# A change to a kernel

A Trainium2 kernel in raw Bass. Each change is traced through the code before it is run; then its result is given, and at the end why.

## The inputs

The reference program's inputs, by name, type and shape:

~~~text
L0_attn_x: float32 [16, 1024, 256]
L0_attn_W_ret: float32 [256, 256]
L0_attn_b_ret: float32 [256]
L0_attn_ln1_scale: float32 [256]
L0_attn_ln1_bias: float32 [256]
L0_attn_W1: float32 [256, 1024]
L0_attn_b1: float32 [1024]
L0_attn_W2: float32 [1024, 256]
L0_attn_b2: float32 [256]
L0_attn_ln2_scale: float32 [256]
L0_attn_ln2_bias: float32 [256]
L0_ffn_W_fc: float32 [1024, 256]
L0_ffn_ln_w: float32 [1024]
L0_ffn_ln_b: float32 [1024]
L0_ffn_W_proj: float32 [256, 1024]
~~~

## The kernel

This version passes the check below.

~~~python
from contextlib import ExitStack
import concourse.bass as bass
from concourse import mybir
F32 = mybir.dt.float32
F16 = mybir.dt.float16
U32 = mybir.dt.uint32
ALU = mybir.AluOpType
ACT = mybir.ActivationFunctionType
AX_X = mybir.AxisListType.X
P = 128
H = 256
F = 1024
KC = H // P
FC = F // P
TILES = 4
TOK = TILES * P
HALF = 512
NG = 4
LAG = 2
LAG2 = 3
EARLY1 = 1
EARLY = 2
SQ = 3
NORM_SCALE = 2.0 ** 10
PART_SCALE = 2.0 ** 14
GATE_SCALE = 2.0 ** 6
EPS = 1e-5
class Step:
    def __init__(self, pair, offset):
        self.pair, self.offset = pair, offset
    def shift(self, n):
        return Step(self.pair, self.offset + n)
    @property
    def parity(self):
        return self.offset % 2
    def value(self, per, n):
        return self.pair * (2 * per) + (self.offset * per + n)
def preln_retention_ffn_ternary_kernel(nc, x, W_ret, b_ret, ln1_scale, ln1_bias, W1, b1, W2, b2,
                                       ln2_scale, ln2_bias, W_fc, ln_w, ln_b, W_proj, out):
    B, S, _ = x.shape
    BLOCKS = B * S // TOK
    assert S == 2 * TOK and BLOCKS % 2 == 0
    x_flat = x.rearrange("b s d -> (b s) d")
    out_flat = out.rearrange("b s d -> (b s) d")
    with ExitStack() as ctx:
        def sb(name, shape, dt=F32):
            return ctx.enter_context(nc.sbuf_tensor(name, shape, dt))
        def sem(name):
            return ctx.enter_context(nc.semaphore(name))
        wret_hi, wret_lo = sb("wret_hi", [P, KC, H], F16), sb("wret_lo", [P, KC, H], F16)
        w1_hi, w1_lo = sb("w1_hi", [P, KC, F], F16), sb("w1_lo", [P, KC, F], F16)
        w2_hi, w2_lo = sb("w2_hi", [P, FC, H], F16), sb("w2_lo", [P, FC, H], F16)
        qfc = sb("qfc", [P, KC, F], F16)
        qproj = sb("qproj", [P, FC, H], F16)
        wret_raw, w1_raw = sb("wret_raw", [P, KC, H]), sb("w1_raw", [P, KC, F])
        wfc_raw, wproj_raw = sb("wfc_raw", [P, FC, H]), sb("wproj_raw", [P, KC, F])
        bret_col, s1_col, bias1_col = sb("bret_col", [P, KC]), sb("s1_col", [P, KC]), sb("bias1_col", [P, KC])
        b1_col, lnw_col, lnb_col = sb("b1_col", [P, FC]), sb("lnw_col", [P, FC]), sb("lnb_col", [P, FC])
        s1_row, hbias_row, b2_row = sb("s1_row", [P, H]), sb("hbias_row", [P, H]), sb("b2_row", [P, H])
        s2_row, bias2_row = sb("s2_row", [P, H]), sb("bias2_row", [P, H])
        cs_row, bp_row = sb("cs_row", [P, H]), sb("bp_row", [P, H])
        gate_col = sb("gate_col", [P, FC])
        ident, ones = sb("ident", [P, P]), sb("ones", [P, P])
        halves = sb("halves", [P, TOK])
        expo = sb("expo", [P, TILES])
        abs_sum = sb("abs_sum", [P, 2])
        thr, nthr = sb("thr", [P, 2]), sb("nthr", [P, 2])
        peak, peak_all = sb("peak", [P, 5]), sb("peak_all", [P, 5])
        pow2, ipow2 = sb("pow2", [P, 5]), sb("ipow2", [P, 5])
        part_inv = sb("part_inv", [P, 5])
        w1_peak, w1_inv = sb("w1_peak", [P, KC]), sb("w1_inv", [P, KC])
        ret_scale, w1_scale, w2_scale, gate_back = (sb(n, [P, 1]) for n in
                                                    ("ret_scale", "w1_scale", "w2_scale", "gate_back"))
        x_in, x_bias = sb("x_in", [P, 2, TILES, H]), sb("x_bias", [P, 2, TILES, H])
        x0, hs, xhat = sb("x0", [P, TILES, H]), sb("hs", [P, TILES, H]), sb("xhat", [P, TILES, H])
        h_res = sb("h_res", [P, 2, TILES, H])
        z = sb("z", [P, TILES, H])
        x1, x2 = sb("x1", [P, 2, TILES, H]), sb("x2", [P, TILES, H])
        g2 = sb("g2", [P, FC, TOK])
        square = sb("square", [P, SQ, TOK])
        g_sum = sb("g_sum", [P, 2, TOK])
        y = sb("y", [P, 2, TILES, H])
        x0T_hi, x0T_lo = sb("x0T_hi", [P, KC, TOK], F16), sb("x0T_lo", [P, KC, TOK], F16)
        xhT_hi, xhT_lo = sb("xhT_hi", [P, KC, TOK], F16), sb("xhT_lo", [P, KC, TOK], F16)
        x2T_hi, x2T_lo = sb("x2T_hi", [P, KC, TOK], F16), sb("x2T_lo", [P, KC, TOK], F16)
        tanh, ret = sb("tanh", [P, KC, TOK]), sb("ret", [P, 2, KC, TOK])
        g1T_hi, g1T_lo = sb("g1T_hi", [P, FC, TOK], F16), sb("g1T_lo", [P, FC, TOK], F16)
        g2T_hi, g2T_lo = sb("g2T_hi", [P, FC, TOK], F16), sb("g2T_lo", [P, FC, TOK], F16)
        def over(buffer, pattern, **sizes):
            return buffer[:].rearrange(pattern, **sizes)
        scratch = [g2[:, 4 * n:4 * n + 4].rearrange("p c n -> p (c n)") for n in range(2)]
        qproj_f = over(y, "p s t n -> p (s t) n")
        w2_raw = over(x1, "p s t n -> p (s t) n")
        lhs_bc = [buffer[:].bitcast(F32).rearrange("p c (e n) -> p (c e) n", n=P)[:, 0:FC] for buffer in (g2T_hi, g2T_lo)]
        LN = ("x", "h", "z", "1")
        bn = {n: sb(f"bn_{n}", [P, TILES, 6]) for n in LN}
        mv = {n: sb(f"mv_{n}", [P, TILES, 2]) for n in LN}
        neg_mean = {n: sb(f"neg_mean_{n}", [P, TILES]) for n in LN}
        var_eps = {n: sb(f"var_eps_{n}", [P, TILES]) for n in LN + ("g",)}
        rstd = {n: sb(f"rstd_{n}", [P, TILES]) for n in LN + ("g",)}
        g_back = sb("g_back", [P, TILES])
        neg_mean_g, mean_sq, mean2 = (sb(n, [P, TILES]) for n in ("neg_mean_g", "mean_sq", "mean2"))
        acc = [ctx.enter_context(nc.psum_tensor(f"acc{j}", [P, 2, H], F32)) for j in range(2)]
        ring = [ctx.enter_context(nc.psum_tensor(f"ring{j}", [P, HALF], F32)) for j in range(NG)]
        front = [ctx.enter_context(nc.psum_tensor(f"front{j}", [P, HALF], F32)) for j in range(2)]
        w_loaded, q_loaded, v_loaded = sem("w_loaded"), sem("q_loaded"), sem("v_loaded")
        pool_setup, dve_setup, act_setup, pe_setup = (sem(n) for n in
                                                      ("pool_setup", "dve_setup", "act_setup", "pe_setup"))
        x_loaded, y_stored = [sem("x_loaded0"), sem("x_loaded1")], [sem("y_stored0"), sem("y_stored1")]
        bn_done = {n: sem(f"bn_done_{n}") for n in LN}
        mv_done = {n: sem(f"mv_done_{n}") for n in LN}
        st_ready = {n: sem(f"st_ready_{n}") for n in LN + ("g",)}
        rs_done = {n: sem(f"rs_done_{n}") for n in LN + ("g",)}
        x0_ready, xbias_ready = sem("x0_ready"), sem("xbias_ready")
        x0_transposed, x0_hi, x0_lo = sem("x0_transposed"), sem("x0_hi"), sem("x0_lo")
        gates_ready, tanh_ready, scan_ready = sem("gates_ready"), sem("tanh_ready"), sem("scan_ready")
        ret_back, hs_ready = sem("ret_back"), sem("hs_ready")
        xhat_ready, hmul_done, hres_ready = sem("xhat_ready"), sem("hmul_done"), sem("hres_ready")
        xh_transposed, xh_hi, xh_lo = sem("xh_transposed"), sem("xh_hi"), sem("xh_lo")
        up1, gelu1, g1_hi, g1_lo = sem("up1"), sem("gelu1"), sem("g1_hi"), sem("g1_lo")
        down1, z_ready = sem("down1"), sem("z_ready")
        zn_done, zmul_done, x1_ready = sem("zn_done"), sem("zmul_done"), sem("x1_ready")
        x2_ready, x1b_ready, gback_ready = sem("x2_ready"), sem("x1b_ready"), sem("gback_ready")
        x2_transposed, x2_hi, x2_lo = sem("x2_transposed"), sem("x2_hi"), sem("x2_lo")
        up2, gelu2 = sem("up2"), sem("gelu2")
        g2_hi, g2_lo, squared = sem("g2_hi"), sem("g2_lo"), sem("squared")
        g_added, sq_added = sem("g_added"), sem("sq_added")
        g_totals, g_means, g_diff = sem("g_totals"), sem("g_means"), sem("g_diff")
        down2, centred, y_ready = sem("down2"), sem("centred"), sem("y_ready")
        block = ctx.enter_context(nc.Block())
        def steps(engine, step, first, between=None):
            for k in range(-2, first):
                if k == 1 and between:
                    between()
                step(Step(0, k))
            last = BLOCKS - 2
            with engine.Fori(0, (last - first) // 2) as pair:
                step(Step(pair, first), middle=True)
                step(Step(pair, first + 1), middle=True)
            for k in range(last, BLOCKS + 2):
                step(Step(0, k))
        def wait_alone(engine, past, past_value, semaphore, value):
            if not isinstance(value, int):
                engine.compute_val(value)
            engine.wait_ge(past, past_value)
            engine.wait_ge(semaphore, value)
        def runs(k, middle, shift):
            return middle or 0 <= k.offset + shift < BLOCKS
        def add_chunk(engine, b, n, c, src, slots, done, added):
            engine.wait_ge(done, b.value(FC, c + 1))
            if c > 1:
                engine.wait_ge(added, b.value(FC - 1, c - 1))
            engine.tensor_tensor(g_sum[:, n], src[:, 0] if c == 1 else g_sum[:, n], src[:, c % slots], ALU.add)\
                .then_inc(added, 1)
        def half_pairs(b):
            return b.pair + b.offset // 2
        @block.sync
        def _(sp):
            def load(k):
                sp.dma_start(x_in[:, k.parity], x_flat[bass.ts(k.value(1, 0), TOK), :]
                             .rearrange("(t p) d -> p t d", p=P)).then_inc(x_loaded[k.parity], 16)
            load(Step(0, 0))
            for dst, src in ((w1_raw, W1), (w2_raw, W2), (wret_raw, W_ret)):
                sp.dma_start(dst[:], src.rearrange("(c p) d -> p c d", p=P)).then_inc(w_loaded, 16)
            load(Step(0, 1))
            for dst, src in ((wfc_raw, W_fc), (wproj_raw, W_proj)):
                sp.dma_start(dst[:], src.rearrange("(c p) d -> p c d", p=P)).then_inc(q_loaded, 16)
            def step(k, middle=False):
                if runs(k, middle, 3) and runs(k, middle, 1):
                    sp.wait_ge(xbias_ready, k.shift(1).value(1, 1))
                    load(k.shift(3))
                if runs(k, middle, -2):
                    b = k.shift(-2)
                    sp.wait_ge(y_ready, b.value(1, 1))
                    sp.dma_start(out_flat[bass.ts(b.value(1, 0), TOK), :].rearrange("(t p) d -> p t d", p=P),
                                 y[:, b.parity]).then_inc(y_stored[b.parity], 16)
            for k in range(-1, 3):
                step(Step(0, k))
            with sp.Fori(0, (BLOCKS - 3 - 3) // 2) as pair:
                step(Step(pair, 3), middle=True)
                step(Step(pair, 4), middle=True)
            for k in range(BLOCKS - 3, BLOCKS + 2):
                step(Step(0, k))
            for s in y_stored:
                sp.wait_ge(s, 16 * BLOCKS // 2)
        @block.gpsimd
        def _(pool):
            pool.memset(ident[:], 0.0).then_inc(pool_setup, 1)
            pool.memset(ones[:], 1.0).then_inc(pool_setup, 1)
            pool.memset(halves[:], 0.5).then_inc(pool_setup, 1)
            pool.memset(expo[:], -0.5).then_inc(pool_setup, 1)
            pool.wait_ge(pool_setup, 4)
            pool.affine_select(out=ident[:], in_=ident[:], compare_op=ALU.not_equal, fill=1.0,
                               base=0, pattern=[[-1, P]], channel_multiplier=1).then_inc(pool_setup, 1)
            pool.wait_ge(dve_setup, PEAKS)
            pool.partition_all_reduce(peak_all[:], peak[:], P, bass.bass_isa.ReduceOp.max)\
                .then_inc(pool_setup, 1)
            pool.wait_ge(dve_setup, SCALES)
            def inverse_root(n, b):
                pool.wait_ge(st_ready[n], b.value(1, 1))
                pool.tensor_tensor(rstd[n][:], var_eps[n][:], expo[:], ALU.pow).then_inc(rs_done[n], 1)
                wait_alone(pool, pool_setup, 6, rs_done[n], b.value(1, 1))
            def normalise(dst, src, n, done):
                for t in range(TILES):
                    last = pool.tensor_scalar(dst[:, t], src[:, t], neg_mean[n][:, t:t + 1],
                                              rstd[n][:, t:t + 1], ALU.add, ALU.mult)
                last.then_inc(done, 1)
            def over_tiles(row):
                return row[:, None, :].to_broadcast([P, TILES, H])
            def step(k, middle=False):
                if runs(k, middle, -2):
                    b = k.shift(-2)
                    inverse_root("g", b)
                    pool.tensor_scalar(g_back[:], rstd["g"][:], gate_back[:, 0:1], None, ALU.mult)\
                        .then_inc(gback_ready, 1)
                if runs(k, middle, -1):
                    b = k.shift(-1)
                    inverse_root("1", b)
                    normalise(x2, x1[:, b.parity], "1", x2_ready)
                    pool.wait_ge(x2_ready, b.value(1, 1))
                    if not middle and b.offset == 0:
                        pool.wait_ge(dve_setup, SETUP_END)
                    pool.tensor_tensor(x1[:, b.parity], x1[:, b.parity], over_tiles(bp_row), ALU.add)\
                        .then_inc(x1b_ready, 1)
                if runs(k, middle, 1):
                    b = k.shift(1)
                    if not middle and b.offset == 0:
                        pool.wait_ge(x_loaded[0], 16)
                    pool.tensor_tensor(x_bias[:, b.parity], x_in[:, b.parity], over_tiles(bias2_row), ALU.add)\
                        .then_inc(xbias_ready, 1)
                    inverse_root("h", b)
                    normalise(xhat, hs, "h", xhat_ready)
                    pool.wait_ge(xhat_ready, b.value(1, 1))
                    pool.tensor_tensor(h_res[:, b.parity], xhat[:], over_tiles(s1_row), ALU.mult)\
                        .then_inc(hmul_done, 1)
                    pool.wait_ge(hmul_done, b.value(1, 1))
                    pool.tensor_tensor(h_res[:, b.parity], h_res[:, b.parity], over_tiles(hbias_row), ALU.add)\
                        .then_inc(hres_ready, 1)
                if runs(k, middle, 2):
                    b = k.shift(2)
                    inverse_root("x", b)
                    normalise(x0, x_in[:, b.parity], "x", x0_ready)
                if runs(k, middle, -1):
                    for c in range(1, FC):
                        add_chunk(pool, k.shift(-1), 1, c, square, SQ, squared, sq_added)
                if runs(k, middle, 0):
                    inverse_root("z", k)
                    normalise(x1[:, k.parity], z, "z", zn_done)
                    pool.wait_ge(zn_done, k.value(1, 1))
                    pool.tensor_tensor(x1[:, k.parity], x1[:, k.parity], over_tiles(s2_row), ALU.mult)\
                        .then_inc(zmul_done, 1)
                    pool.wait_ge(zmul_done, k.value(1, 1))
                    pool.tensor_tensor(x1[:, k.parity], x1[:, k.parity], x_bias[:, k.parity], ALU.add)\
                        .then_inc(x1_ready, 1)
            steps(pool, step, 2)
        @block.scalar
        def _(act):
            cols = ((s1_col, ln1_scale), (bias1_col, ln1_bias), (b1_col, b1), (lnw_col, ln_w), (lnb_col, ln_b),
                    (bret_col, b_ret))
            rows = ((s1_row, ln1_scale), (hbias_row, ln1_bias), (b2_row, b2), (s2_row, ln2_scale),
                    (bias2_row, ln2_bias))
            for dst, src in cols:
                with nc.allow_non_contiguous_dma("a few hundred elements, once"):
                    act.dma_start(dst[:], src.rearrange("(c p) -> p c", p=P)).then_inc(v_loaded, 16)
            for dst, src in rows:
                act.dma_start(dst[:], src.partition_broadcast(P)).then_inc(v_loaded, 16)
            act.wait_ge(w_loaded, 16 * 3)
            act.wait_ge(dve_setup, SCALES)
            act.activation(wret_hi[:], wret_raw[:], ACT.Copy, scale=part_inv[:, 0:1]).then_inc(act_setup, 1)
            for kc in range(KC):
                act.activation(w1_hi[:, kc], w1_raw[:, kc], ACT.Copy, scale=w1_inv[:, kc:kc + 1])\
                    .then_inc(act_setup, 1)
            act.activation(w2_hi[:], w2_raw, ACT.Copy, scale=part_inv[:, 2:3]).then_inc(act_setup, 1)
            act.wait_ge(q_loaded, 16 * 2)
            for n, raw in enumerate((wfc_raw, wproj_raw)):
                act.activation(scratch[n], raw[:].rearrange("p c d -> p (c d)"), ACT.Abs,
                               accum_out=abs_sum[:, n:n + 1]).then_inc(act_setup, 1)
            def high_parts(b, dst, transposed, done):
                for m in range(KC):
                    act.wait_ge(transposed, b.value(KC, m + 1))
                    act.activation(dst[:, m], front[m][:], ACT.Copy).then_inc(done, 1)
            def gelu_second(b, c):
                act.wait_ge(up2, b.value(FC, c + 1))
                act.activation(g2[:, c], ring[c % NG][:], ACT.Gelu, scale=1.0 / NORM_SCALE).then_inc(gelu2, 1)
            def gelu_and_high(k, c):
                g = ring[c % NG]
                act.wait_ge(up1, k.value(FC, c + 1))
                act.activation(g[:], g[:], ACT.Gelu_apprx_tanh, bias=b1_col[:, c:c + 1],
                               scale=w1_scale[:, 0:1]).then_inc(gelu1, 1)
                act.wait_ge(gelu1, k.value(FC, c + 1))
                act.activation(g1T_hi[:, c], g[:], ACT.Copy, scale=part_inv[:, 4:5]).then_inc(g1_hi, 1)
            def step(k, middle=False):
                for c in range(FC):
                    if runs(k, middle, 0):
                        gelu_and_high(k, c)
                    if c == X0T_AT and runs(k, middle, 1):
                        high_parts(k.shift(1), x0T_hi, x0_transposed, x0_hi)
                    if c == GATES_AT and runs(k, middle, 1):
                        for m in range(KC):
                            act.wait_ge(gates_ready, k.shift(1).value(KC, m + 1))
                            act.activation(tanh[:, m], front[m][:], ACT.Tanh, bias=bret_col[:, m:m + 1],
                                           scale=ret_scale[:, 0:1]).then_inc(tanh_ready, 1)
                    if c == X2T_AT and runs(k, middle, -1):
                        high_parts(k.shift(-1), x2T_hi, x2_transposed, x2_hi)
                if runs(k, middle, -1):
                    gelu_second(k.shift(-1), 0)
                for c in range(FC):
                    if runs(k, middle, -1):
                        b = k.shift(-1)
                        if c + 1 < FC:
                            gelu_second(b, c + 1)
                        act.wait_ge(gelu2, b.value(FC, c + 1))
                        act.activation(g2T_hi[:, c], g2[:, c], ACT.Copy, scale=gate_col[:, c:c + 1])\
                            .then_inc(g2_hi, 1)
                        if c >= SQ:
                            act.wait_ge(sq_added, b.value(FC - 1, max(c - SQ, 1)))
                        act.activation(square[:, c % SQ], g2[:, c], ACT.Square).then_inc(squared, 1)
                    if c == XHAT_AT and runs(k, middle, 1):
                        high_parts(k.shift(1), xhT_hi, xh_transposed, xh_hi)
            steps(act, step, 2)
        @block.vector
        def _(dve):
            count = [0]
            def link(instruction):
                count[0] += 1
                instruction.then_inc(dve_setup, 1)
                dve.wait_ge(dve_setup, count[0])
            def largest(n, src):
                link(dve.tensor_reduce(out=peak[:, n:n + 1], in_=src, axis=AX_X, op=ALU.max,
                                       apply_absolute_value=True))
            dve.wait_ge(v_loaded, 16 * 11)
            dve.wait_ge(w_loaded, 16 * 3)
            link(dve.tensor_reduce(out=w1_peak[:], in_=w1_raw[:], axis=AX_X, op=ALU.max,
                                   apply_absolute_value=True))
            link(dve.tensor_tensor(w1_peak[:], w1_peak[:], s1_col[:], ALU.mult))
            dve.wait_ge(pe_setup, PE_BIAS)
            link(dve.tensor_tensor(b1_col[:], front[0][:, 0:FC], b1_col[:], ALU.add))
            for n, src in enumerate((wret_raw[:].rearrange("p c n -> p (c n)"), w1_peak[:],
                                     w2_raw.rearrange("p c n -> p (c n)"), lnw_col[:], b1_col[:])):
                largest(n, src)
            assert count[0] == PEAKS
            dve.wait_ge(pool_setup, 6)
            link(dve.scalar_tensor_tensor(peak_all[:, 4:5], peak_all[:, 1:2], float(H), peak_all[:, 4:5],
                                          ALU.mult, ALU.add))
            link(dve.tensor_scalar(peak_all[:], peak_all[:], 2.0 ** -60, None, ALU.max))
            link(dve.tensor_single_scalar(pow2[:].bitcast(U32), peak_all[:].bitcast(U32), 0x7F800000,
                                          ALU.bitwise_and))
            link(dve.reciprocal(ipow2[:], pow2[:]))
            link(dve.tensor_scalar(part_inv[:], ipow2[:], PART_SCALE, None, ALU.mult))
            link(dve.tensor_scalar(w1_inv[:], s1_col[:], part_inv[:, 1:2], None, ALU.mult))
            link(dve.tensor_scalar(ret_scale[:], pow2[:, 0:1], 0.5 / (NORM_SCALE * PART_SCALE), None, ALU.mult))
            link(dve.tensor_scalar(w1_scale[:], pow2[:, 1:2], 1.0 / (NORM_SCALE * PART_SCALE), None, ALU.mult))
            link(dve.tensor_scalar(w2_scale[:], pow2[:, 2:3], pow2[:, 4:5], None, ALU.mult))
            link(dve.tensor_scalar(w2_scale[:], w2_scale[:], PART_SCALE ** -2, None, ALU.mult))
            link(dve.tensor_scalar(gate_back[:], pow2[:, 3:4], 1.0 / GATE_SCALE, None, ALU.mult))
            link(dve.tensor_scalar(gate_col[:], lnw_col[:], ipow2[:, 3:4], GATE_SCALE, ALU.mult, ALU.mult))
            link(dve.tensor_scalar(bret_col[:], bret_col[:], 0.5, None, ALU.mult))
            link(dve.tensor_scalar(s1_row[:], s1_row[:], 1.0 / NORM_SCALE, None, ALU.mult))
            link(dve.tensor_tensor(hbias_row[:], hbias_row[:], b2_row[:], ALU.add))
            assert count[0] == SCALES
            dve.wait_ge(act_setup, 1)
            link(dve.scalar_tensor_tensor(wret_lo[:], wret_raw[:], part_inv[:, 0:1], wret_hi[:],
                                          ALU.mult, ALU.subtract))
            for kc in range(KC):
                dve.wait_ge(act_setup, 2 + kc)
                link(dve.scalar_tensor_tensor(w1_lo[:, kc], w1_raw[:, kc], w1_inv[:, kc:kc + 1], w1_hi[:, kc],
                                              ALU.mult, ALU.subtract))
            dve.wait_ge(act_setup, 2 + KC)
            link(dve.scalar_tensor_tensor(w2_lo[:], w2_raw, part_inv[:, 2:3], w2_hi[:], ALU.mult, ALU.subtract))
            assert count[0] == PARTS
            def ternary():
                dve.wait_ge(pe_setup, PE_SUMS)
                link(dve.tensor_scalar(thr[:], ring[0][:, 0:2], 0.5 / (H * F), 0.5e-6, ALU.mult, ALU.add))
                link(dve.tensor_scalar(nthr[:], thr[:], -1.0, None, ALU.mult))
                for n, raw in enumerate((wfc_raw, wproj_raw)):
                    flat = raw[:].rearrange("p c d -> p (c d)")
                    link(dve.tensor_scalar(scratch[n], flat, nthr[:, n:n + 1], None, ALU.is_lt))
                    link(dve.scalar_tensor_tensor(flat, flat, thr[:, n:n + 1], scratch[n],
                                                  ALU.is_gt, ALU.subtract))
                assert count[0] == TERNARY
                for c in range(FC):
                    link(dve.tensor_scalar(lhs_bc[0][:, c], ones[:], gate_col[:, c:c + 1], None, ALU.mult))
                    link(dve.tensor_scalar(lhs_bc[1][:, c], ones[:], lnb_col[:, c:c + 1], None, ALU.mult))
                assert count[0] == TERNARY + 2 * FC
            def ternary_back():
                for n in range(4):
                    dve.wait_ge(pe_setup, PE_SUMS + n + 1)
                    kc, c0 = n // 2, 4 * (n % 2)
                    link(dve.tensor_copy(qfc[:, kc, c0 * P:(c0 + 4) * P], ring[n][:]))
                for n in range(4):
                    dve.wait_ge(pe_setup, PE_SUMS + 4 + n + 1)
                    link(dve.tensor_copy(qproj[:, 2 * n:2 * n + 2].rearrange("p c d -> p (c d)"), ring[n][:]))
                    link(dve.tensor_copy(qproj_f[:, 2 * n:2 * n + 2].rearrange("p c d -> p (c d)"), ring[n][:]))
                assert count[0] == BACK
                dve.wait_ge(pe_setup, PE_ROWS)
                link(dve.tensor_copy(cs_row[:], acc[0][:, 0]))
                link(dve.tensor_copy(bp_row[:], acc[1][:, 0]))
                assert count[0] == SETUP_END
            def statistics(n, b, src, var_scale, eps):
                for t in range(TILES):
                    last = dve.bn_stats(bn[n][:, t], src[:, t])
                last.then_inc(bn_done[n], 1)
                wait_alone(dve, dve_setup, PARTS, bn_done[n], b.value(1, 1))
                for t in range(TILES):
                    last = dve.bn_aggr(mv[n][:, t], bn[n][:, t])
                last.then_inc(mv_done[n], 1)
                dve.wait_ge(mv_done[n], b.value(1, 1))
                dve.tensor_scalar(neg_mean[n][:], mv[n][:, :, 0], -1.0, None, ALU.mult)
                dve.tensor_scalar(var_eps[n][:], mv[n][:, :, 1], var_scale, eps, ALU.mult, ALU.add)\
                    .then_inc(st_ready[n], 1)
            def low_parts(b, dst_hi, dst_lo, hi_done, lo_done):
                for m in range(KC):
                    dve.wait_ge(hi_done, b.value(KC, m + 1))
                    dve.tensor_tensor(dst_lo[:, m], front[m][:], dst_hi[:, m], ALU.subtract).then_inc(lo_done, 1)
            def finish(b, middle):
                dve.wait_ge(g_totals, b.value(1, 1))
                dve.tensor_scalar(neg_mean_g[:], front[0][:, 0:TILES], -1.0 / F, None, ALU.mult).then_inc(g_means, 1)
                dve.tensor_scalar(mean_sq[:], front[0][:, TILES:2 * TILES], 1.0 / F, EPS, ALU.mult, ALU.add)\
                    .then_inc(g_means, 1)
                dve.wait_ge(g_means, b.value(3, 1))
                dve.tensor_tensor(mean2[:], neg_mean_g[:], neg_mean_g[:], ALU.mult).then_inc(g_means, 1)
                dve.wait_ge(g_means, b.value(3, 3))
                dve.tensor_tensor(mean2[:], mean_sq[:], mean2[:], ALU.subtract).then_inc(g_diff, 1)
                dve.wait_ge(g_diff, b.value(1, 1))
                dve.tensor_scalar(var_eps["g"][:], mean2[:], EPS, None, ALU.max).then_inc(st_ready["g"], 1)
                if middle or b.offset >= 2:
                    dve.wait_ge(y_stored[b.parity], half_pairs(b) * 16)
                dve.wait_ge(down2, b.value(1, 1))
                for t in range(TILES):
                    last = dve.scalar_tensor_tensor(y[:, b.parity, t], cs_row[:], neg_mean_g[:, t:t + 1],
                                                    acc[t // 2][:, t % 2], ALU.mult, ALU.add)
                last.then_inc(centred, 1)
            def finish_out(b):
                dve.wait_ge(gback_ready, b.value(1, 1))
                dve.wait_ge(x1b_ready, b.value(1, 1))
                dve.wait_ge(centred, b.value(1, 1))
                for t in range(TILES):
                    last = dve.scalar_tensor_tensor(y[:, b.parity, t], y[:, b.parity, t], g_back[:, t:t + 1],
                                                    x1[:, b.parity, t], ALU.mult, ALU.add)
                last.then_inc(y_ready, 1)
            def step(k, middle=False):
                if runs(k, middle, -2):
                    finish(k.shift(-2), middle)
                for c in range(FC):
                    if runs(k, middle, 0):
                        dve.wait_ge(g1_hi, k.value(FC, c + 1))
                        dve.scalar_tensor_tensor(g1T_lo[:, c], ring[c % NG][:], part_inv[:, 4:5], g1T_hi[:, c],
                                                 ALU.mult, ALU.subtract).then_inc(g1_lo, 1)
                    if c == FINISH_AT and runs(k, middle, -2):
                        finish_out(k.shift(-2))
                    if c == X0T_AT and runs(k, middle, 1):
                        low_parts(k.shift(1), x0T_hi, x0T_lo, x0_hi, x0_lo)
                    if c == GATES_AT and runs(k, middle, 1):
                        b = k.shift(1)
                        for m in range(KC):
                            dve.wait_ge(tanh_ready, b.value(KC, m + 1))
                            first = b.parity == 0
                            dve.tensor_tensor_scan(ret[:, b.parity, m], halves[:], tanh[:, m],
                                                   -2.0 if first else ret[:, 0, m, TOK - 1:TOK],
                                                   ALU.mult, ALU.add).then_inc(scan_ready, 1)
                    if c == STAT1_AT and runs(k, middle, -1):
                        b = k.shift(-1)
                        dve.wait_ge(x1_ready, b.value(1, 1))
                        statistics("1", b, x1[:, b.parity], NORM_SCALE ** -2, EPS * NORM_SCALE ** -2)
                    if c == RET_AT and runs(k, middle, 1):
                        b = k.shift(1)
                        for j in range(2):
                            dve.wait_ge(ret_back, b.value(2, j + 1))
                            dve.scalar_tensor_tensor(hs[:, 2 * j:2 * j + 2].rearrange("p t d -> p (t d)"),
                                                     front[j][:], NORM_SCALE / 4,
                                                     x0[:, 2 * j:2 * j + 2].rearrange("p t d -> p (t d)"),
                                                     ALU.mult, ALU.add).then_inc(hs_ready, 1)
                        dve.wait_ge(hs_ready, b.value(2, 2))
                        statistics("h", b, hs, NORM_SCALE ** -2, EPS)
                    if c == X2T_AT and runs(k, middle, -1):
                        low_parts(k.shift(-1), x2T_hi, x2T_lo, x2_hi, x2_lo)
                    if c == STATX_AT and runs(k, middle, 2):
                        b = k.shift(2)
                        dve.wait_ge(x_loaded[b.parity], half_pairs(b) * 16 + 16)
                        statistics("x", b, x_in[:, b.parity], NORM_SCALE ** -2, EPS * NORM_SCALE ** -2)
                if runs(k, middle, 0):
                    dve.wait_ge(down1, k.value(1, 1))
                    dve.wait_ge(hres_ready, k.value(1, 1))
                    for j in range(2):
                        dve.scalar_tensor_tensor(z[:, 2 * j:2 * j + 2], acc[j][:], w2_scale[:, 0:1],
                                                 h_res[:, k.parity, 2 * j:2 * j + 2], ALU.mult, ALU.add)\
                            .then_inc(z_ready, 1)
                for c in range(FC):
                    if runs(k, middle, -1):
                        b = k.shift(-1)
                        if c > 0:
                            add_chunk(dve, b, 0, c, g2, FC, gelu2, g_added)
                        dve.wait_ge(g2_hi, b.value(FC, c + 1))
                        dve.scalar_tensor_tensor(g2T_lo[:, c], g2[:, c], gate_col[:, c:c + 1],
                                                 g2T_hi[:, c], ALU.mult, ALU.subtract).then_inc(g2_lo, 1)
                    if c == XHAT_AT and runs(k, middle, 1):
                        low_parts(k.shift(1), xhT_hi, xhT_lo, xh_hi, xh_lo)
                    if c == STATZ_AT and runs(k, middle, 0):
                        dve.wait_ge(z_ready, k.value(2, 2))
                        statistics("z", k, z, 1.0, EPS)
                if not middle and k.offset == -1:
                    ternary()
            steps(dve, step, 4, ternary_back)
        @block.tensor
        def _(pe):
            def transposes(src, done):
                for m in range(KC):
                    for t in range(TILES):
                        last = pe.transpose(front[m][:, t * P:(t + 1) * P], src[:, t, m * P:(m + 1) * P], ident[:])
                    last.then_inc(done, 1)
            pe.wait_ge(w_loaded, 16 * 3)
            pe.wait_ge(v_loaded, 16 * 11)
            pe.wait_ge(pool_setup, 5)
            for c in range(FC):
                for kc in range(KC):
                    last = pe.matmul(front[0][:, c:c + 1], w1_raw[:, kc, c * P:(c + 1) * P], bias1_col[:, kc:kc + 1],
                                     start=(kc == 0), stop=(kc == KC - 1))
            last.then_inc(pe_setup, 1)
            pe.wait_ge(act_setup, 2 + KC + 2)
            pe.matmul(ring[0][:, 0:2], ones[:], abs_sum[:], start=True, stop=True).then_inc(pe_setup, 1)
            pe.wait_ge(dve_setup, PARTS)
            def ternary():
                pe.wait_ge(dve_setup, TERNARY)
                for kc in range(KC):
                    for c0 in (0, 4):
                        for c in range(c0, c0 + 4):
                            last = pe.transpose(ring[2 * kc + c0 // 4][:, (c - c0) * P:(c - c0 + 1) * P],
                                                wfc_raw[:, c, kc * P:(kc + 1) * P], ident[:])
                        last.then_inc(pe_setup, 1)
                for n in range(4):
                    pe.wait_ge(dve_setup, TERNARY + 2 * FC + n + 1)
                    for c in (2 * n, 2 * n + 1):
                        for kc in range(KC):
                            last = pe.transpose(ring[n][:, ((c % 2) * KC + kc) * P:((c % 2) * KC + kc + 1) * P],
                                                wproj_raw[:, kc, c * P:(c + 1) * P], ident[:])
                    last.then_inc(pe_setup, 1)
                pe.wait_ge(dve_setup, BACK)
                pe.wait_ge(z_ready, 2)
                for n in range(2):
                    for c in range(FC):
                        last = pe.matmul(acc[n][:, 0], lhs_bc[n][:, c], qproj_f[:, c],
                                         start=(c == 0), stop=(c == FC - 1))
                last.then_inc(pe_setup, 1)
                pe.wait_ge(dve_setup, SETUP_END)
            def products(dst, parts, first=True, last=True, **kw):
                for n, (lhsT, rhs) in enumerate(parts):
                    mm = pe.matmul(dst, lhsT, rhs, start=first and n == 0, stop=last and n == len(parts) - 1, **kw)
                return mm
            def up_first(k, c):
                cols = slice(c * P, (c + 1) * P)
                products(ring[c % NG][:], [
                    p for kc in range(KC) for p in ((w1_hi[:, kc, cols], xhT_hi[:, kc]),
                                                    (w1_hi[:, kc, cols], xhT_lo[:, kc]),
                                                    (w1_lo[:, kc, cols], xhT_hi[:, kc]))]).then_inc(up1, 1)
            def down_first(k, c):
                pe.wait_ge(g1_lo, k.value(FC, c + 1))
                for t in range(TILES):
                    cols = slice(t * P, (t + 1) * P)
                    mm = products(acc[t // 2][:, t % 2], ((g1T_hi[:, c, cols], w2_hi[:, c]),
                                                          (g1T_hi[:, c, cols], w2_lo[:, c]),
                                                          (g1T_lo[:, c, cols], w2_hi[:, c])),
                                  first=c == 0 and t % 2 == 0, last=c == FC - 1, skip_group_check=True)
                if c == FC - 1:
                    mm.then_inc(down1, 1)
            def up_second(b, c):
                if c >= NG:
                    pe.wait_ge(gelu2, b.value(FC, c - NG + 1))
                products(ring[c % NG][:], [
                    (qfc[:, kc, c * P:(c + 1) * P], part[:, kc])
                    for kc in range(KC) for part in (x2T_hi, x2T_lo)]).then_inc(up2, 1)
            def totals(b):
                pe.wait_ge(g_added, b.value(FC - 1, FC - 1))
                pe.wait_ge(sq_added, b.value(FC - 1, FC - 1))
                for n in range(2):
                    for t in range(TILES):
                        last = pe.matmul(front[0][:, n * TILES + t:n * TILES + t + 1], g_sum[:, n, t * P:(t + 1) * P],
                                         ones[:, 0:1], start=n == 0 and t == 0, stop=True, skip_group_check=True)
                last.then_inc(g_totals, 1)
            def down_second(b, c):
                pe.wait_ge(g2_lo, b.value(FC, c + 1))
                for t in range(TILES):
                    cols = slice(t * P, (t + 1) * P)
                    mm = products(acc[t // 2][:, t % 2], ((g2T_hi[:, c, cols], qproj[:, c]),
                                                          (g2T_lo[:, c, cols], qproj[:, c])),
                                  first=c == 0 and t % 2 == 0, last=c == FC - 1, skip_group_check=True)
                if c == FC - 1:
                    mm.then_inc(down2, 1)
            def starts_early(k, middle):
                return middle or k.offset > 1
            def step(k, middle=False):
                if runs(k, middle, 0) and not starts_early(k, middle):
                    pe.wait_ge(xh_lo, k.value(KC, KC))
                if not middle and k.offset == 0:
                    pe.wait_ge(dve_setup, PARTS + 1)
                for c in range(FC + LAG):
                    if c < FC and runs(k, middle, 0) and not (c < EARLY1 and starts_early(k, middle)):
                        up_first(k, c)
                    if c >= LAG and runs(k, middle, 0):
                        if c == LAG and (middle or k.offset >= 2):
                            pe.wait_ge(centred, k.shift(-2).value(1, 1))
                        down_first(k, c - LAG)
                    if c == TOTALS_AT and runs(k, middle, -2):
                        totals(k.shift(-2))
                    if c == X0T_AT and runs(k, middle, 1):
                        if runs(k, middle, -2):
                            pe.wait_ge(g_means, k.shift(-2).value(3, 2))
                        pe.wait_ge(x0_ready, k.shift(1).value(1, 1))
                        transposes(x0, x0_transposed)
                    if c == GATES_AT and runs(k, middle, 1):
                        pe.wait_ge(x0_lo, k.shift(1).value(KC, KC))
                        for m in range(KC):
                            cols = slice(m * P, (m + 1) * P)
                            products(front[m][:], [
                                p for kc in range(KC) for p in ((wret_hi[:, kc, cols], x0T_hi[:, kc]),
                                                                (wret_hi[:, kc, cols], x0T_lo[:, kc]),
                                                                (wret_lo[:, kc, cols], x0T_hi[:, kc]))])\
                                .then_inc(gates_ready, 1)
                    if c == RET_AT and runs(k, middle, 1):
                        b = k.shift(1)
                        pe.wait_ge(scan_ready, b.value(KC, KC))
                        for t in range(TILES):
                            for m in range(KC):
                                mm = pe.transpose(front[t // 2][:, (t % 2) * H + m * P:(t % 2) * H + (m + 1) * P],
                                                  ret[:, b.parity, m, t * P:(t + 1) * P], ident[:])
                            if t % 2:
                                mm.then_inc(ret_back, 1)
                    if c == X2T_AT and runs(k, middle, -1):
                        if runs(k, middle, 1):
                            pe.wait_ge(hs_ready, k.shift(1).value(2, 2))
                        pe.wait_ge(x2_ready, k.shift(-1).value(1, 1))
                        transposes(x2, x2_transposed)
                    ahead = c - (FC + LAG - 1 - EARLY)
                    if 0 <= ahead < EARLY and runs(k, middle, -1):
                        if ahead == 0:
                            pe.wait_ge(x2_lo, k.shift(-1).value(KC, KC))
                        up_second(k.shift(-1), ahead)
                for c in range(EARLY, FC + LAG2):
                    if runs(k, middle, -1):
                        if c < FC:
                            up_second(k.shift(-1), c)
                        if c >= LAG2:
                            if c == LAG2 and runs(k, middle, 0):
                                pe.wait_ge(z_ready, k.value(2, 2))
                            ahead = c - (FC + LAG2 - 1 - EARLY1)
                            if 0 <= ahead < EARLY1 and runs(k, middle, 1) and starts_early(k.shift(1), middle):
                                if ahead == 0:
                                    pe.wait_ge(xh_lo, k.shift(1).value(KC, KC))
                                up_first(k.shift(1), ahead)
                            down_second(k.shift(-1), c - LAG2)
                    if c == XHAT_AT and runs(k, middle, 1):
                        pe.wait_ge(xhat_ready, k.shift(1).value(1, 1))
                        transposes(xhat, xh_transposed)
            steps(pe, step, 2, ternary)
X0T_AT, GATES_AT, STAT1_AT, RET_AT, X2T_AT = 1,3,2,5,6
TOTALS_AT = 1
FINISH_AT, STATX_AT = 3,4
XHAT_AT, STATZ_AT = 2,7
PEAKS = 3 + 5
SCALES = PEAKS + 15
PARTS = SCALES + 2 + KC
TERNARY = PARTS + 6
BACK = TERNARY + 2 * FC + 4 + 8
SETUP_END = BACK + 2
PE_BIAS = 1
PE_SUMS = 2
PE_ROWS = PE_SUMS + 8 + 1
_INS = ["L0_attn_x", "L0_attn_W_ret", "L0_attn_b_ret", "L0_attn_ln1_scale", "L0_attn_ln1_bias", "L0_attn_W1",
        "L0_attn_b1", "L0_attn_W2", "L0_attn_b2", "L0_attn_ln2_scale", "L0_attn_ln2_bias", "L0_ffn_W_fc",
        "L0_ffn_ln_w", "L0_ffn_ln_b", "L0_ffn_W_proj"]
_OUTS = [((16, 1024, 256), "float32")]
def kernel(**inputs):
    import numpy as _np
    import concourse.bacc as _bacc
    from concourse import mybir as _mybir
    from concourse.bass_utils import run_bass_kernel_spmd as _run
    nc = _bacc.Bacc("TRN2", target_bir_lowering=False, num_devices=1)
    arrays, args = {}, []
    for name in _INS:
        a = _np.ascontiguousarray(inputs[name])
        arrays[f"in_{name}_dram"] = a
        args.append(nc.dram_tensor(f"in_{name}_dram", a.shape, _mybir.dt.from_np(a.dtype), kind="ExternalInput").ap())
    for i, (shape, dtype) in enumerate(_OUTS):
        dt = _mybir.dt.from_np(_np.dtype(dtype))
        args.append(nc.dram_tensor(f"out_{i}_dram", shape, dt, kind="ExternalOutput").ap())
    preln_retention_ffn_ternary_kernel(nc, *args)
    r = _run(nc, [arrays], core_ids=[0])
    got = tuple(r.results[0][f"out_{i}_dram"] for i in range(len(_OUTS)))
    return got[0]
~~~

## The check

Each version is built for the chip and then run in the instruction-level simulator with its race detector on. The run must end, and the outputs must be finite and agree with the reference within bounds. A version can fail by a data race, a semaphore race, a deadlock, NaN or inf, wrong values, a read of memory that it has not written, or a refusal by the build. The simulator fills memory that was never written with NaN and refuses most reads of bytes that still belong to an earlier tile.

## Change 1, to the kernel above

~~~diff
--- before.py
+++ after.py
@@ -413,23 +413,25 @@
                     dve.wait_ge(hi_done, b.value(KC, m + 1))
                     dve.tensor_tensor(dst_lo[:, m], front[m][:], dst_hi[:, m], ALU.subtract).then_inc(lo_done, 1)
             def finish(b, middle):
-                dve.wait_ge(g_totals, b.value(1, 1))
-                dve.tensor_scalar(neg_mean_g[:], front[0][:, 0:TILES], -1.0 / F, None, ALU.mult).then_inc(g_means, 1)
-                dve.tensor_scalar(mean_sq[:], front[0][:, TILES:2 * TILES], 1.0 / F, EPS, ALU.mult, ALU.add)\
+                dve.wait_ge(g_totals, b.value(2, 1))
+                dve.tensor_scalar(neg_mean_g[:], front[1][:, 0:TILES], -1.0 / F, None, ALU.mult).then_inc(g_means, 1)
+                dve.wait_ge(g_means, b.value(3, 1))
+                if middle or b.offset >= 2:
+                    dve.wait_ge(y_stored[b.parity], half_pairs(b) * 16)
+                dve.wait_ge(down2, b.value(1, 1))
+                for t in range(TILES):
+                    last = dve.scalar_tensor_tensor(y[:, b.parity, t], cs_row[:], neg_mean_g[:, t:t + 1],
+                                                    acc[t // 2][:, t % 2], ALU.mult, ALU.add)
+                last.then_inc(centred, 1)
+            def variance_g(b):
+                dve.wait_ge(g_totals, b.value(2, 2))
+                dve.tensor_scalar(mean_sq[:], front[1][:, TILES:2 * TILES], 1.0 / F, EPS, ALU.mult, ALU.add)\
                     .then_inc(g_means, 1)
-                dve.wait_ge(g_means, b.value(3, 1))
                 dve.tensor_tensor(mean2[:], neg_mean_g[:], neg_mean_g[:], ALU.mult).then_inc(g_means, 1)
                 dve.wait_ge(g_means, b.value(3, 3))
                 dve.tensor_tensor(mean2[:], mean_sq[:], mean2[:], ALU.subtract).then_inc(g_diff, 1)
                 dve.wait_ge(g_diff, b.value(1, 1))
                 dve.tensor_scalar(var_eps["g"][:], mean2[:], EPS, None, ALU.max).then_inc(st_ready["g"], 1)
-                if middle or b.offset >= 2:
-                    dve.wait_ge(y_stored[b.parity], half_pairs(b) * 16)
-                dve.wait_ge(down2, b.value(1, 1))
-                for t in range(TILES):
-                    last = dve.scalar_tensor_tensor(y[:, b.parity, t], cs_row[:], neg_mean_g[:, t:t + 1],
-                                                    acc[t // 2][:, t % 2], ALU.mult, ALU.add)
-                last.then_inc(centred, 1)
             def finish_out(b):
                 dve.wait_ge(gback_ready, b.value(1, 1))
                 dve.wait_ge(x1b_ready, b.value(1, 1))
@@ -446,6 +448,8 @@
                         dve.wait_ge(g1_hi, k.value(FC, c + 1))
                         dve.scalar_tensor_tensor(g1T_lo[:, c], ring[c % NG][:], part_inv[:, 4:5], g1T_hi[:, c],
                                                  ALU.mult, ALU.subtract).then_inc(g1_lo, 1)
+                    if c == TOTALS_AT[1] - 1 and runs(k, middle, -2):
+                        variance_g(k.shift(-2))
                     if c == FINISH_AT and runs(k, middle, -2):
                         finish_out(k.shift(-2))
                     if c == X0T_AT and runs(k, middle, 1):
@@ -503,8 +507,10 @@
             steps(dve, step, 4, ternary_back)
         @block.tensor
         def _(pe):
-            def transposes(src, done):
+            def transposes(src, done, totals_of=None):
                 for m in range(KC):
+                    if m == 1 and totals_of:
+                        pe.wait_ge(g_means, totals_of.value(3, 2))
                     for t in range(TILES):
                         last = pe.transpose(front[m][:, t * P:(t + 1) * P], src[:, t, m * P:(m + 1) * P], ident[:])
                     last.then_inc(done, 1)
@@ -568,13 +574,11 @@
                 products(ring[c % NG][:], [
                     (qfc[:, kc, c * P:(c + 1) * P], part[:, kc])
                     for kc in range(KC) for part in (x2T_hi, x2T_lo)]).then_inc(up2, 1)
-            def totals(b):
-                pe.wait_ge(g_added, b.value(FC - 1, FC - 1))
-                pe.wait_ge(sq_added, b.value(FC - 1, FC - 1))
-                for n in range(2):
-                    for t in range(TILES):
-                        last = pe.matmul(front[0][:, n * TILES + t:n * TILES + t + 1], g_sum[:, n, t * P:(t + 1) * P],
-                                         ones[:, 0:1], start=n == 0 and t == 0, stop=True, skip_group_check=True)
+            def totals(b, n):
+                pe.wait_ge((g_added, sq_added)[n], b.value(FC - 1, FC - 1))
+                for t in range(TILES):
+                    last = pe.matmul(front[1][:, n * TILES + t:n * TILES + t + 1], g_sum[:, n, t * P:(t + 1) * P],
+                                     ones[:, 0:1], start=n == 0 and t == 0, stop=True, skip_group_check=True)
                 last.then_inc(g_totals, 1)
             def down_second(b, c):
                 pe.wait_ge(g2_lo, b.value(FC, c + 1))
@@ -599,13 +603,11 @@
                         if c == LAG and (middle or k.offset >= 2):
                             pe.wait_ge(centred, k.shift(-2).value(1, 1))
                         down_first(k, c - LAG)
-                    if c == TOTALS_AT and runs(k, middle, -2):
-                        totals(k.shift(-2))
+                    if c in TOTALS_AT and runs(k, middle, -2):
+                        totals(k.shift(-2), TOTALS_AT.index(c))
                     if c == X0T_AT and runs(k, middle, 1):
-                        if runs(k, middle, -2):
-                            pe.wait_ge(g_means, k.shift(-2).value(3, 2))
                         pe.wait_ge(x0_ready, k.shift(1).value(1, 1))
-                        transposes(x0, x0_transposed)
+                        transposes(x0, x0_transposed, k.shift(-2) if runs(k, middle, -2) else None)
                     if c == GATES_AT and runs(k, middle, 1):
                         pe.wait_ge(x0_lo, k.shift(1).value(KC, KC))
                         for m in range(KC):
@@ -651,8 +653,8 @@
                         pe.wait_ge(xhat_ready, k.shift(1).value(1, 1))
                         transposes(xhat, xh_transposed)
             steps(pe, step, 2, ternary)
-X0T_AT, GATES_AT, STAT1_AT, RET_AT, X2T_AT = 1,3,2,5,6
-TOTALS_AT = 1
+X0T_AT, GATES_AT, STAT1_AT, RET_AT, X2T_AT = 2,4,2,6,7
+TOTALS_AT = (1, 2)
 FINISH_AT, STATX_AT = 3,4
 XHAT_AT, STATZ_AT = 2,7
 PEAKS = 3 + 5
~~~

### Trace

1. The hunks, in order.
- DVE `finish` waits `g_totals` at `b.value(2, 1)`, reads the sums from `front[1][:, 0:TILES]`, then goes on to `centred`.
- New `variance_g` waits `g_totals` at `(2, 2)`, reads `front[1][:, 4:8]`, and makes `mean_sq`, `mean2` and `var_eps["g"]`.
- DVE `step` calls `variance_g` at c == `TOTALS_AT[1] - 1` = 1.
- PE `transposes` takes `totals_of`, with a `g_means` wait before m == 1 only.
- PE `totals(b, n)` is one half: one wait, four matmuls into `front[1]`, one increment.
- PE `step` calls `totals` at c = 1 and c = 2. The `g_means` wait moves into `transposes`.
- `X0T_AT, GATES_AT, STAT1_AT, RET_AT, X2T_AT` = 2,4,2,6,7 and `TOTALS_AT = (1, 2)`.

2. Counts of `g_totals`. Each block adds two from PE. Block 0 waits for 1 and 2, block 1 for 3 and 4, and block 14 for 29 and 30. In the loop, `value(2, n)` is pair*4 + offset*2 + n, which agrees. `g_means` still gets three per block: `neg_mean_g` 3b+1, `mean_sq` 3b+2, `mean2` 3b+3. The PE wait for 3b+2 therefore covers both reads of `front[1]`.

3. Data inside `variance_g`. `mean2` reads `neg_mean_g`, and `finish` has waited for 3b+1. The subtraction waits for 3b+3, which covers `mean_sq` and the square. `g_diff` guards the last operation. The next block's write of `neg_mean_g` follows `finish_out`'s wait on `centred` and the 3b+3 wait. Pool's old read of `var_eps["g"]` ended before `gback_ready`, awaited in the previous `finish_out`. These close.

4. Does `variance_g` at DVE c = 1 deadlock? It needs PE's second totals at c = 2. Before that PE issues `up_first(k, 2)`, waits for `centred` of k-2 (DVE `finish`, already passed), and runs `down_first(k, 0)`, which needs `g1_lo` of chunk 0 (DVE c = 0). `sq_added` comes from Pool's step k-1. DVE itself needs chunk 1 from `up_first(k, 1)`, already issued. No cycle. PE's m == 1 transpose then waits for 3b+2, which DVE supplies at c = 1 with nothing further from PE.

5. The shifted positions. At c = 2, ACT and DVE handle x0 after chunk 2, and PE has issued `up_first(k, 2)`. Gates at 4 wait for `x0_lo`. RET at 6 waits for `scan_ready`, which implies the tanh reads are over. X2T at 7 waits for `hs_ready`, made at DVE c = 6. `ahead` is c - 7, so `up_second(…, 0)` at c = 7 follows the x2 transposes and waits for `x2_lo`; DVE supplies it after chunk 7, which PE issued earlier in that trip. It writes `ring[0]`, last holding chunk 4, and `down_first(k, 5)` has waited for six `g1_lo`. At c = 8, `ring[1]` held chunk 5 and is covered too. `finish_out` at 3 follows `variance_g` at 1, so Pool can deliver `gback_ready`. These close.

6. Is `front[1]` free at c = 1? For k from 2 to BLOCKS-1, PE waited for both `xh_lo` of k in the previous step. For k = BLOCKS and BLOCKS+1, the last user is the x2 transpose, and `x2_lo` was awaited before `up_second`. `front[0]` at m == 0 is free by the same `xh_lo` wait. Closed.

7. Accumulation bits. The n = 0, t = 0 matmul has `start=True`, which clears the bits of the whole bank. By the Trainium skill's PSUM page, a later matmul without it overwrites where the bit is clear. Columns 4..7 therefore hold fresh totals, and no other write to `front[1]` falls between c = 1 and c = 2. The values are right.

8. `g_sum` reuse. DVE overwrites `g_sum[:, 0]` after waiting for 2b+1. Pool overwrites `g_sum[:, 1]` in step k after `inverse_root("g", …)`, whose `st_ready` follows `g_totals` 2b+2. Closed.

9. Does DVE's first read meet PE's second write? After `g_totals` 2b+1, DVE reads `front[1][:, 0:4]`; PE's next half writes `front[1][:, 4:8]`. Each `front` tensor is 512 fp32 = 2 KiB, one bank, and all 128 partitions take part. The new `totals` has only `pe.wait_ge((g_added, sq_added)[n], …)` before its matmuls. In a step with k in 2..BLOCKS-1, c == LAG == 2 runs `pe.wait_ge(centred, k.shift(-2).value(1, 1))` before `totals(…, 1)`. `centred` follows the read of `front[1]` through the `g_means` wait. Ordered there, in the middle trips as well.

10. The tail. BLOCKS = 16*1024/512 = 32. At k = 32 and 33, `runs(k, middle, 0)` is false, and the `centred` wait sits under `if c >= LAG and runs(k, middle, 0)`, so it is skipped. For k = 32, b = 30: PE at c = 1 waits for `g_added`, writes columns 0..3, and posts `g_totals` 61. At c = 2 it waits only for `sq_added` of block 30, which Pool's step 31 supplies without DVE's `finish(30)`. It then writes columns 4..7. DVE on 61 starts `tensor_scalar(neg_mean_g[:], front[1][:, 0:TILES], …)`, and nothing orders that read against the four matmuls. Step 33 repeats it with 63 for b = 31.

11. Is that overlap a fault when the columns differ? The PSUM page states that a TensorE write and a VectorE read in one bank and one quadrant at once raise `PSUM_COLLISION`, disjoint columns included, and that guarding must be by bank. The earlier code avoided it by posting one `g_totals` after all eight matmuls. If `sq_added` arrives early, PE issues the second half directly after the first while DVE is just starting on the increment; if it arrives late, the two may miss each other in time, yet stay unordered.

12. Remaining overwrites of `front[1]`. The x2 transposes at k = 32 wait for `x2_ready`, which Pool reaches only after `inverse_root("g", 30)`, hence after `mean_sq`. The x0 transposes wait for `g_means` 3b+2. Both close.

13. Weighing. Values, counts and progress hold on every step. The one fault is the unordered bank sharing in steps 32 and 33, between DVE's read of columns 0..3 and PE's write of columns 4..7 in `front[1]`. The bytes are disjoint, so a checker that compares bytes alone would let it through; one that treats a PSUM bank as a unit reports it. The forecast is a data race of the bank-conflict kind in the drain steps, with a pass as the alternative.

Verdict before the run: it fails with a data race (chance of passing: 36 in 100).

### Result

The version failed with a data race.

~~~text
PsumBankConflict: PSUM bank conflict (core 0): DVE READ(front1) and the earlier PE WRITE(front1) both use PSUM bank 7, partitions 0-31, and nothing orders them: the earlier instruction is PE instruction #9297 and engine DVE is only synchronized with PE instructions through #9293.
Prior Instruction I-4815 :  PE Matmult out=[dt.float32@front1_set+7:[[512, 128], [1, 1]]] in=[dt.float32@ones_set:[[128, 128], [1, 1]], dt.float32@g_sum_set+896:[[1024, 128], [1, 128]]] start_tensor_calc=False stop_tensor_calc=True tile_size=(128, 128) tile_position=(0, 0)  update:S[g_totals]++1
Current Instruction I-2731 : DVE TensorScalarPtr wait:S[g_totals]>=61 out=[dt.float32@neg_mean_g_set:[[4, 128], [1, 4]]] in=[dt.float32@front1_set:[[512, 128], [1, 4]], -0.0009765625] op0=AluOpType.mult reverse0=False op1=AluOpType.bypass reverse1=False apply_transpose=False is_tensor_scalar_addr=False is_scalar_tensor_tensor=False is_tensor_tensor_scan=False negate_second_output=False  update:S[g_means]++1
~~~

## Trying a fix

Step 10 found this fault. DVE's wait for 61 = 2*30+1 is block 30's first half; PE's write to `front1_set+7` from `g_sum_set+896` is n = 1, t = 3. The second half needs `g_means` at 3b+1, posted by the conflicting read itself.

~~~diff
--- before.py
+++ after.py
@@ -577,4 +577,6 @@
             def totals(b, n):
                 pe.wait_ge((g_added, sq_added)[n], b.value(FC - 1, FC - 1))
+                if n == 1:
+                    pe.wait_ge(g_means, b.value(3, 1))
                 for t in range(TILES):
                     last = pe.matmul(front[1][:, n * TILES + t:n * TILES + t + 1], g_sum[:, n, t * P:(t + 1) * P],
~~~

The wait puts the second four matmuls after the DVE read of columns 0..3, in steps 32 and 33 too. It cannot form a cycle: `finish` posts 3b+1 after needing only the first half. The uncounted increments 3b+2 and 3b+3 come after `g_totals` 2b+2, hence after this wait. In steps up to 31 `centred` already implies it. The remaining risk is a fault in the shifted positions that this conflict hid, which looks small. Chance of passing: 88 in 100.

The patched version passed the check.

The pass confirms that a wait on `g_means` at 3b+1 is enough order, and that no other fault was hidden from this check; the patched version was not run on a chip. It cures the fault: the second half now starts only after the read is done. In steps 32 and 33 it gives up the overlap of that read with the second half. The same wait could stand in PE `step`, before the call for the second half.

## Why change 1 failed

The deciding rule, conflict by bank and not by bytes, is in the message and in the Trainium skill's PSUM page. Before the change, one `g_totals` post after all eight matmuls put all of a block's totals writes to the bank ahead of the first DVE read of them, in the drain steps too. A run on a chip can go wrong if the accesses overlap in time: that page reports `PSUM_COLLISION` and wrong read data even for disjoint columns (not run).

The trace in hindsight. Steps 9 and 10 decided it, and both hold: the `centred` wait orders the read in steps 2 to 31 and is skipped at 32 and 33. The result settles the doubt in steps 11 and 13: the checker treats the bank as the unit, so disjoint columns do not save the version. The second occurrence, at 63 for b = 31, is not named by the message; the patched version closes it with the same wait, because `totals` serves both drain steps.

To carry over. When one semaphore post over a PSUM bank is split so that a reader starts after the first part, check that the writer's next part is ordered after that read, or uses another bank or other 32-partition quadrants. Check it also in the drain steps, where a guard such as `runs(k, middle, 0)` removes waits that gave the order by accident.
